# A change to a kernel

A Trainium2 kernel in raw Bass. Each change is traced through the code before it is run; then its result is given, and at the end why.

## The inputs

The reference program's inputs, by name, type and shape:

~~~text
x: float32 [3125, 256]
src: int32 [53125]
dst: int32 [53125]
edge_attr_3: float32 [53125, 3]
edge_type_8: int32 [53125]
L0_gnn_Wl1: float32 [256, 256]
L0_gnn_Wr1: float32 [256, 256]
L0_gnn_att1: float32 [4, 64]
L0_gnn_b1: float32 [256]
L0_gnn_Wl2: float32 [256, 256]
L0_gnn_Wr2: float32 [256, 256]
L0_gnn_att2: float32 [1, 256]
L0_gnn_b2: float32 [256]
L0_ffn_W_fx: float32 [256, 512]
L0_ffn_b_fx: float32 [512]
L0_ffn_W_x: float32 [256, 512]
L0_ffn_b_x: float32 [512]
L0_ffn_W_slice: float32 [64, 64]
L0_ffn_b_slice: float32 [64]
L0_ffn_W_q: float32 [64, 64]
L0_ffn_W_k: float32 [64, 64]
L0_ffn_W_v: float32 [64, 64]
L0_ffn_W_out: float32 [512, 256]
L0_ffn_b_out: float32 [256]
L0_ffn_temperature: float32 [1, 8, 1, 1]
L1_gnn_weight: float32 [8, 256, 256]
L1_gnn_h_bias: float32 [256]
L1_gnn_loop_weight: float32 [256, 256]
L1_ffn_W_gat: float32 [256, 16]
L1_ffn_att_src: float32 [4, 4]
L1_ffn_att_dst: float32 [4, 4]
L1_ffn_b_gat: float32 [16]
L1_ffn_ln_gamma: float32 [16]
L1_ffn_ln_beta: float32 [16]
L1_ffn_W1: float32 [4, 256, 512]
L1_ffn_b1: float32 [4, 512]
L1_ffn_W2: float32 [4, 512, 256]
L1_ffn_b2: float32 [4, 256]
L1_ffn_edge_index: int32 [2, 65536]
L2_gnn_W1: float32 [256, 256]
L2_gnn_b1: float32 [256]
L2_gnn_W2: float32 [256, 256]
L2_gnn_b2: float32 [256]
L2_ffn_router_w: float32 [32, 256]
L2_ffn_router_b: float32 [32]
L2_ffn_W1: float32 [32, 256, 64]
L2_ffn_b1: float32 [32, 64]
L2_ffn_W2: float32 [32, 64, 256]
L2_ffn_b2: float32 [32, 256]
L3_gnn_W: float32 [256, 256]
L3_gnn_a_src: float32 [8, 32]
L3_gnn_a_dst: float32 [8, 32]
L3_gnn_edge_W: float32 [256, 3]
L3_gnn_edge_b: float32 [256]
L3_gnn_bias: float32 [256]
L3_ffn_Wg: float32 [256, 8]
L3_ffn_bg: float32 [8]
L3_ffn_W1: float32 [8, 256, 1024]
L3_ffn_b1: float32 [8, 1024]
L3_ffn_W2: float32 [8, 1024, 256]
L3_ffn_b2: float32 [8, 256]
~~~

## The kernel

This version passes the check below. Parts that the changes do not touch are left out, as marked.

~~~python
from contextlib import ExitStack
import numpy as np
import concourse.bass as bass
from concourse import mybir
F = mybir.dt.float32
BF = mybir.dt.bfloat16
I32 = mybir.dt.int32
U32 = mybir.dt.uint32
ALU = mybir.AluOpType
ACT = mybir.ActivationFunctionType
AX = mybir.AxisListType.X
PE_ENGINE = mybir.EngineType.PE
DVE_ENGINE = mybir.EngineType.DVE
N = 3125
NB = 25
D = 256
LASTP = N - 24 * 128
# ... lines 18 to 23 stand in the diff
        self.n = self.base = 0
    def up(self):
        self.n += 1
        return self.step
    def at(self, k):
        assert k > 0
        return self.first + (self.base + k) * self.step
    def now(self):
        return self.first + self.n * self.step
class Ring:
    def __init__(self, nc, name, size):
        self.slots = [Sem(nc.alloc_semaphore(f"{name}{i}"), 16) for i in range(size)]
    def sem(self, t):
        return self.slots[t % len(self.slots)].sem
    def up(self, t):
        return self.slots[t % len(self.slots)].up()
    def at(self, t):
        s = self.slots[t % len(self.slots)]
        return s.at(t // len(self.slots) + 1)
class Kernel:
# ... lines 44 to 46 left out
        self.idle, self.lasting = [], set()
        self.bounds = {}
        self.edges = ExitStack()
        self.ps = [nc.alloc_psum_tensor(f"ps{i}", [128, 512], F) for i in range(8)]
    def sem(self, name, step=1, lasting=False):
        if name not in self.sems:
            if self.idle and not lasting:
                old = min(self.idle, key=Sem.now)
                self.idle.remove(old)
                self.sems[name] = Sem(old.sem, step, old.now())
            else:
                self.sems[name] = Sem(self.nc.alloc_semaphore(name), step)
            if lasting:
                self.lasting.add(name)
        return self.sems[name]
    def ring(self, name, size):
        if name not in self.rings:
            self.rings[name] = Ring(self.nc, name, size)
        return self.rings[name]
    def begin(self):
        self.idle += [s for name, s in self.sems.items() if name not in self.lasting]
        self.sems = {name: s for name, s in self.sems.items() if name in self.lasting}
        for s in self.sems.values():
            s.base = s.n
        for r in self.rings.values():
            for s in r.slots:
                s.base = s.n
# ... lines 74 to 77 left out
        def sb(n, shape, dt=F):
            return es.enter_context(self.nc.sbuf_tensor(self.nm(n), shape, dt))
        return sb
    def dram(self, name, shape, dt=F):
        return self.nc.dram_tensor(name, shape, dt).ap()
def fence(k):
    nc, met = k.nc, k.sem("fence_met", lasting=True)
    nc.vector.drain().then_inc(met.sem, met.up())
    nc.scalar.drain().then_inc(met.sem, met.up())
    nc.tensor.drain().then_inc(met.sem, met.up())
    nc.sync.drain().then_inc(met.sem, met.up())
    nc.vector.wait_ge(met.sem, met.now())
    nc.scalar.wait_ge(met.sem, met.now())
    nc.tensor.wait_ge(met.sem, met.now())
    nc.sync.wait_ge(met.sem, met.now())
    nc.gpsimd.wait_ge(met.sem, met.now())
def chain(k, op, *args, **kw):
    done = k.sem("vector_step", lasting=True)
    k.nc.vector.wait_ge(done.sem, done.now())
    return op(*args, **kw).then_inc(done.sem, done.up())
def step(k, ins):
    done = k.sem("vector_step", lasting=True)
    return ins.then_inc(done.sem, done.up())
def after_steps(k, engine):
    done = k.sem("vector_step", lasting=True)
    engine.wait_ge(done.sem, done.now())
def bc(ap, shape):
    return ap.to_broadcast(shape)
# ... lines 106 to 109 left out
def mm(k, out, lhsT, rhs, start=True, stop=True):
    return k.nc.tensor.matmul(out, lhsT, rhs, start=start, stop=stop, skip_group_check=True)
# ... lines 112 to 115 left out
def send(k, table, index, in_):
    return k.nc.gpsimd.indirect_dma_start(
        out=table, out_offset=bass.IndirectOffsetOnAxis(ap=index, axis=0), in_=in_, in_offset=None, oob_is_err=False)
class Offsets:
    def __init__(self, k, engine, offs, top):
        self.k, self.engine, self.offs, self.top = k, engine, offs, top
        self.at = None
# ... lines 123 to 130 left out
def constants(k):
    nc = k.nc
    al = nc.alloc_sbuf_tensor
    k.begin()
    k.ident = al("ident", [128, 128], F)
    k.identb = al("identb", [128, 128], BF)
    k.ltri = al("ltri", [128, 128], F)
    k.lmask = al("lmask", [128, 128], F)
    k.ones = al("ones", [128, 128], F)
# ... lines 140 to 143 left out
    k.tiles = al("tiles", [128, 576], F)
    k.pidx = al("pidx", [128, 1], F)
    set_up, made = k.sem("constants_set"), k.sem("constants_made")
    def pool():
        gp = nc.gpsimd
        gp.wait_ge(set_up.sem, set_up.at(2))
        gp.affine_select(out=k.ident[:, :], in_=k.ident[:, :], compare_op=ALU.not_equal, fill=1.0, base=0,
                         pattern=[[-1, 128]], channel_multiplier=1).then_inc(made.sem, made.up())
        gp.affine_select(out=k.ltri[:, :], in_=k.ones[:, :], compare_op=ALU.is_gt, fill=0.0, base=0,
                         pattern=[[1, 128]], channel_multiplier=-1).then_inc(made.sem, made.up())
        gp.affine_select(out=k.lmask[:, :], in_=k.ones[:, :], compare_op=ALU.is_gt, fill=0.0, base=0,
                         pattern=[[-1, 128]], channel_multiplier=1).then_inc(made.sem, made.up())
        gp.iota(k.iof[:, :], pattern=[[1, 128]], base=0, channel_multiplier=0,
                allow_small_or_imprecise_dtypes=True).then_inc(made.sem, made.up())
        gp.iota(k.tiles[:, :], pattern=[[1, 576]], base=0, channel_multiplier=0,
                allow_small_or_imprecise_dtypes=True).then_inc(made.sem, made.up())
        gp.iota(k.pidx[:, :], pattern=[[0, 1]], base=0, channel_multiplier=1,
                allow_small_or_imprecise_dtypes=True).then_inc(made.sem, made.up())
    def vector():
        vec = nc.vector
# ... lines 164 to 174 left out
class Graph:
    def __init__(self, k, name, E, T, TS, bits):
        self.name, self.T, self.bits, self.half = name, T, bits, 64.0 * E
        self.C = (T + 127) // 128
        self.flags = edge_flags_dram(k, name, T, TS)
        self.rows = k.dram(f"dst_rows_{name}", (T * 128,), BF)
        al = k.alloc(k.edges)
        self.st = al(f"st_{name}", [128, 26])
        self.dl = al(f"dl_{name}", [128, T])
        self.src = al(f"src_{name}", [128, T], U32)
# ... lines 185 to 200 left out
class Keys:
    def __init__(self, k, es, graphs):
        sb = k.alloc(es)
        self.pair = [sb(f"keys{i}", [128, 3, 512]) for i in range(2)]
        self.dst = [sb("dst", [128, n]) for n in (416, 512)]
        self.table = k.dram("attr_rows", (128 * 416, 4))
# ... lines 207 to 212 stand in the diff
        self.starts = sb("starts", [128, 52])
        self.last_stored = k.sem("last_rows_stored", 16, lasting=True)
        self.blk = [sb("blk", [128, g.C]) for g in graphs]
        self.blk128 = [sb("blk128", [128, g.C]) for g in graphs]
        self.window = [sb("window", [128, g.C], U32) for g in graphs]
def make_keys(k, e, a):
    nc = k.nc
    vec, act, sp = nc.vector, nc.scalar, nc.sync
    J = 416
    ei = a['L1_ffn_edge_index']
    with ExitStack() as es:
        sb = k.alloc(es)
# ... lines 225 to 227 left out
        at = sb("at", [128, J, 3])
        far, whole, low = sb("far", [128, 512]), sb("whole", [128, 512], I32), sb("low", [128, 512], I32)
        head = sb("head", [128, 512], I32)
        first = sb("first", [128, 3])
        cleared, loaded = k.sem("edges_cleared"), k.sem("edges_loaded", 16)
        loaded_n, loaded_at = k.sem("second_edges_loaded", 16), k.sem("attrs_loaded", 16)
# ... lines 234 to 258 left out
        def joined(key, bits):
# ... lines 260 to 300 left out
def start_nodes(k, a, x):
# ... lines 302 to 306 left out
    def sync():
# ... lines 308 to 311 left out
        nc.sync.dma_start(x[0:LASTP, 24 * D:], a['x'][3072:N, :]).then_inc(k.nodes_loaded.sem, k.nodes_loaded.up())
# ... lines 313 to 319 left out
def sort_keys(k, e, m, n):
    nc = k.nc
    vec, act, pe = nc.vector, nc.scalar, nc.tensor
    done = k.sem("vector_step", lasting=True)
    with ExitStack() as es:
        sb = k.alloc(es)
# ... lines 326 to 333 left out
        si = sb("si", [128, 26], I32)
        begin, count = sb("begin", [128, 26]), sb("count", [128, 25])
# ... lines 336 to 341 stand in the diff
                at = turns[i][0]
                for g in range(3):
                    pe.wait_ge(done.sem, steps[g])
                    for c in range(4):
                        ins = pe.transpose(k.ps[3 * (i % 2) + g][:, 128 * c:128 * c + 128],
                                           e.pair[at][:, g, 128 * c:128 * c + 128], k.ident[:, :])
                    ins.then_inc(turned.sem, turned.up())
                if i == 0:
                    pe.wait_ge(signed.sem, signed.at(52))
                    mm(k, k.ps[6][:, 0:52], k.ones[:, :], e.signs[:, :]).then_inc(summed.sem, summed.up())
        def scalar():
# ... lines 353 to 358 left out
            for i in range(1, 14, 2):
                act.wait_ge(turned.sem, turned.at(3 * i + 2))
                act.copy(e.pair[turns[i][1]][:, 1, :], k.ps[4][:, :]).then_inc(kept.sem, kept.up())
# ... lines 362 to 377 left out
        def turned_merges(i, at, d):
            turns.append((at, 1 - at))
            to, steps = [], []
            for g in range(4):
                if g < 3 and (i % 2 == 0 or g != 1):
                    vec.wait_ge(turned.sem, turned.at(3 * i + g + 1))
                    out, bank = e.pair[1 - at][:, g, :], k.ps[3 * (i % 2) + g]
# ... lines 385 to 473 left out
        def sync():
# ... lines 475 to 480 stand in the diff
        scalar()
        fence(k)
def place_keys(k, e, m, n):
    nc = k.nc
    vec, act, pe, gp, sp = nc.vector, nc.scalar, nc.tensor, nc.gpsimd, nc.sync
    graphs = (m, n)
    with ExitStack() as es:
        sb = k.alloc(es)
        k.begin()
        keys = [sb("keys", [128, g.C, 128], I32) for g in (m, m, n)]
        hi, own = sb("hi", [128, 5, 128], I32), sb("own", [128, 5, 128], I32)
        match = sb("match", [128, 5, 128])
        dl = [sb("dl", [128, g.C, 128]) for g in graphs]
        dlb = [sb("dlb", [128, g.C, 128], BF) for g in graphs]
        flags = [sb("flags", [128, g.C, 128]) for g in graphs]
        low = sb("low", [128, 5, 128], I32)
        src, typ, ids, src_n = (sb("low", [128, c, 128]) for c in (4, 4, 4, 5))
        stored = [k.sem(f"keys_stored{i}", 16) for i in range(3)]
        fetched = k.ring("keys_fetched", 3).slots
# ... lines 500 to 509 stand in the diff
                sp.wait_ge(flagged.sem, flagged.at(j + 1))
                store(g.flags[128:128 + 128 * g.T], g, flags[j])
            sp.wait_ge(e.rows_stored.sem, e.rows_stored.now())
            sp.wait_ge(lists_stored.sem, lists_stored.at(8))
        def store(dram, g, rows):
            whole, rest = 128 * 128 * (g.C - 1), g.T - 128 * (g.C - 1)
            sp.dma_start(dram[0:whole].rearrange("(c p j) -> p c j", p=128, j=128),
                         rows[:, 0:g.C - 1, :]).then_inc(lists_stored.sem, lists_stored.up())
            sp.dma_start(dram[whole:128 * g.T].rearrange("(p j) -> p j", j=128),
                         rows[0:rest, g.C - 1, :]).then_inc(lists_stored.sem, lists_stored.up())
        def pool():
            gp.wait_ge(e.last_stored.sem, e.last_stored.now())
            for i, j in ((0, 0), (2, 1), (1, 0)):
                gp.wait_ge(stored[i].sem, stored[i].at(1))
                for c in range(graphs[j].C):
                    gather(k, keys[i][:, c, :].bitcast(F), e.sorted[i], e.window[j][:, c:c + 1],
                           513).then_inc(fetched[i].sem, fetched[i].up())
        def places(i, j):
            g = graphs[j]
            C = g.C
            vec.wait_ge(fetched[i].sem, fetched[i].at(C))
# ... lines 531 to 538 left out
            for c in range(C):
                step(k, vec.tensor_scalar(match[:, c, :], own[:, c, :], e.blk[j][:, c:c + 1], None, ALU.is_equal))
            chain(k, vec.scalar_tensor_tensor, out=flags[j][:, :, :], in0=hi[:, 0:C, :], scalar=-FILL,
                  in1=match[:, 0:C, :], op0=ALU.add, op1=ALU.mult)
# ... lines 543 to 549 stand in the diff
            after_steps(k, vec)
            vec.tensor_copy(src[:, :, :], low[:, 0:4, :]).then_inc(split.sem, split.up())
            vec.wait_ge(split.sem, split.at(2))
            chain(k, vec.tensor_scalar, low[:, 0:4, :], keys[0][:, :, :], 7, None, ALU.bitwise_and)
# ... lines 554 to 560 left out
            vec.tensor_copy(src_n[:, :, :], low[:, :, :]).then_inc(split.sem, split.up())
            vec.wait_ge(split.sem, split.at(5))
            vec.wait_ge(fetched[1].sem, fetched[1].at(4))
            chain(k, vec.tensor_scalar, low[:, 0:4, :], keys[1][:, :, :], 65535, None, ALU.bitwise_and)
            after_steps(k, vec)
            vec.tensor_copy(ids[:, :, :], low[:, 0:4, :]).then_inc(split.sem, split.up())
            for i, out in enumerate((m.dl, m.src, k.xtyp, n.dl, n.src, k.ids)):
                vec.wait_ge(turned.sem, turned.at(i + 1))
                bank, T = banks[i], out.shape[1]
                vec.tensor_copy(out[:, 0:min(T, 512)], k.ps[bank][:, 0:min(T, 512)])
                if T > 512:
                    vec.tensor_copy(out[:, 512:T], k.ps[bank + 1][:, 0:T - 512])
        banks = (0, 1, 2, 3, 5, 7)
        def scalar():
            for j in range(2):
# ... lines 576 to 585 stand in the diff
        pool()
        vector()
# ... lines 588 to 590 left out
def gather_attrs(k, n=None):
    gp, ring = k.nc.gpsimd, k.attr_ring
    end = k.T if n is None else k.attrs_begun + n
    for t in range(k.attrs_begun, end):
        if t >= len(ring.slots):
# ... lines 596 to 601 stand in the diff
            engine.wait_ge(s.sem, s.now())
def tile_blocks(k, T, st, blk, offsets):
    vec, pe = k.nc.vector, k.nc.tensor
    halves = [(0, min(T, 512))] + ([(512, T)] if T > 512 else [])
    with ExitStack() as es:
        sb = k.alloc(es)
        first = sb("first", [24, 24])
        col = sb("col", [24, 1])
        above = sb("above", [24, T])
# ... lines 611 to 632 left out
def both_graphs(k, a, x):
    m = Graph(k, "m", 53248 // 128, 440, 448, 15)
    n = Graph(k, "n", 512, 536, 544, 12)
    al = k.alloc(k.edges)
    k.T, k.T2, k.second = m.T, n.T, n
    k.TS, k.TS2 = 448, 544
    k.degree = al("degree", [128, NB])
    k.blk = al("blk_m", [128, m.T])
    offs = al("offs_m", [97, m.T], I32)
    k.off256, k.off768, k.off24, k.off265 = (offs[32 * i:32 * i + 1, :] for i in range(4))
    k.dlA, k.xsrc = m.dl, m.src
    k.xtyp = al("xtyp", [128, m.T], U32)
# ... lines 645 to 650 stand in the diff
        start_nodes(k, a, x)
        sort_keys(k, e, m, n)
        place_keys(k, e, m, n)
# ... lines 654 to 659 stand in the diff
    nc = k.nc
    d = k.dram(f"dsts_{name}", (128 * (TS + 2),))
# ... lines 662 to 664 left out
        cleared, stored = k.sem("edges_cleared"), k.sem("sentinels_stored", 16)
# ... lines 666 to 678 left out
def to_rows(k, src, C, dram, dt=F):
    nc = k.nc
    with ExitStack() as es:
        buf = k.alloc(es)("rows", [128, 4, 128], dt)
        k.begin()
        turned, kept, stored = k.sem("turned"), k.sem("turn_kept"), k.ring("rows_stored", 4)
# ... lines 685 to 711 left out
def seg_softmax(k, L, H, C, T, flags, M=None):
    nc = k.nc
    vec, act, pe, sp = nc.vector, nc.scalar, nc.tensor, nc.sync
    Q, J = H * C, T // C
# ... lines 716 to 722 left out
        sb = k.alloc(es)
# ... lines 724 to 728 left out
        ends = sb("ends", [128, n])
        first, last = sb("first", [128, n]), begins
# ... lines 731 to 734 left out
        side = ends[0:1, 0:256].rearrange("p (a b) -> p a b", a=2)
        cc = sb("cc", [128, 2])
        loaded = k.sem("softmax_loaded", 16)
        turned, kept, gated = k.sem("turned"), k.sem("turn_kept"), k.sem("row_gates_made")
        scanned, ends_turned = k.sem("scanned"), k.sem("scan_ends_turned")
        joined, carried, maxima = k.sem("carries_joined"), k.sem("carries_turned"), k.sem("maxima_made")
# ... lines 741 to 881 left out
    vec, act, pe = nc.vector, nc.scalar, nc.tensor
    x3 = x.rearrange("p (b c) -> p b c", b=NB)
    o3 = out.rearrange("p (b c) -> p b c", b=NB)
    pairs = [(b, min(2, NB - b)) for b in range(0, NB, 2)]
    with ExitStack() as es:
        sb = k.alloc(es)
# ... lines 888 to 892 left out
        var_made, root_made, scales_made = k.sem("variance_made"), k.sem("root_made"), k.sem("scales_made")
        normed_v, normed_a = k.sem("rows_normed_v"), k.sem("rows_normed_a")
        turned, kept_v, kept_a = k.sem("turned"), k.sem("turn_kept_v"), k.sem("turn_kept_a")
# ... lines 896 to 899 left out
        def kept(eng, i):
            if by_vector(i):
                eng.wait_ge(kept_v.sem, kept_v.at(n_vector(i)))
            else:
                eng.wait_ge(kept_a.sem, kept_a.at(i + 1 - n_vector(i)))
# ... lines 905 to 970 left out
def load_row(k, dst, src, loaded):
    k.nc.sync.dma_start(dst[:, :], src.partition_broadcast(128)).then_inc(loaded.sem, loaded.up())
def project_rows(k, xT, w, M, projected, taken, at=0):
# ... lines 974 to 990 left out
def seg_sum(k, T, table, rows, idx, dl, offs, acc, W=D, parts=1, S=8, R=4, begun=False, also=None, meanwhile=None):
    nc = k.nc
    vec, pe, gp = nc.vector, nc.tensor, nc.gpsimd
# ... lines 994 to 996 left out
        sb = k.alloc(es)
# ... lines 998 to 1001 left out
        gathered, summed = k.ring("group_gathered", 6).slots, k.sem("sums_of_group", lasting=True)
        def pool():
            for i in range(G):
                if i >= R:
                    gp.wait_ge(summed.sem, summed.at(i - R + 1))
                for t in range(S * i, S * i + S):
                    gather(k, g[:, t % (R * S), :], table, idx[:, t:t + 1],
                           rows).then_inc(gathered[i % R].sem, gathered[i % R].up())
# ... lines 1010 to 1057 left out
def seg_mean(k, T, table, dl, ex, out, H, kept, W=D, least=1.0e-30, M=None, own=None, x=None):
    nc = k.nc
    vec, act, pe, gp, sp = nc.vector, nc.scalar, nc.tensor, nc.gpsimd, nc.sync
    S, R, V = 4, 4, D + H * (1 if own is None else 2)
# ... lines 1062 to 1068 left out
        sb = k.alloc(es)
# ... lines 1070 to 1075 left out
        both = sb("both", [128, 2, NB, H])
# ... lines 1077 to 1081 left out
        summed, added, cleared = k.sem("group_summed"), k.sem("tile_added"), k.sem("sums_cleared")
# ... lines 1083 to 1094 left out
        def pool():
            if K == S:
                return
            for i in range(G):
                if i >= R:
                    gp.wait_ge(summed.sem, summed.at(i - R + 1))
                for t in range(S * i, S * i + S - K):
                    gather(k, g[:, t % (R * S), 0:W], table, k.xsrc[:, t:t + 1],
                           3200).then_inc(gathered[i % R].sem, gathered[i % R].up())
# ... lines 1104 to 1246 left out
    def __init__(self, k, es, rows, T, done, R=3):
        sb = k.alloc(es)
        self.k, self.rows, self.T, self.done, self.R = k, rows, T, done, R
        self.rowb = sb("rowb", [128, 2, 2048], BF)
        self.oh = sb("ohT", [128, R, 512], BF)
        self.loaded, self.marked = k.ring("dst_rows_loaded", 2), k.sem("dst_marked")
    def load(self):
        sp = self.k.nc.sync
# ... lines 1255 to 1263 left out
        vec, c = self.k.nc.vector, i // 4
# ... lines 1265 to 1274 left out
    vec, act, pe, gp, sp = nc.vector, nc.scalar, nc.tensor, nc.gpsimd, nc.sync
    G = T // 4
    with ExitStack() as es:
        sb = k.alloc(es)
# ... lines 1279 to 1283 left out
        gathered, stored = k.ring("group_gathered", 6).slots, k.ring("pair_stored", 4)
        joined, scaled, relued = k.sem("rows_joined"), k.sem("rows_scaled"), k.sem("leaky_made")
        weighed, summed = k.sem("rows_weighed"), k.sem("heads_summed")
# ... lines 1287 to 1292 left out
        def pool():
            for i in range(G):
                if i >= 4:
                    gp.wait_ge(joined.sem, joined.at(i - 3))
                    gp.wait_ge(stored.sem(i), stored.at(i - 4))
                for t in range(4 * i, 4 * i + 4):
                    gather(k, g[:, t % 16, :], table, k.xsrc[:, t:t + 1],
                           3200).then_inc(gathered[i % 4].sem, gathered[i % 4].up())
# ... lines 1301 to 1395 left out
def gat_tables(k, xT, Wl, Wr, att, bias, xr3, attb, brow, table, h3):
    nc = k.nc
    vec, act, sp = nc.vector, nc.scalar, nc.sync
    with ExitStack() as es:
        sb = k.alloc(es)
# ... lines 1401 to 1404 left out
        loaded, projected, taken = k.sem("weights_loaded", 16), k.sem("projected"), k.sem("projected_kept")
        part_a, part_v = k.sem("parts_kept_a"), k.sem("parts_kept_v")
        stored = k.ring("table_stored", 6)
# ... lines 1408 to 1413 left out
            load_row(k, brow, bias, k.sem("bias_loaded", 16))
# ... lines 1415 to 1419 left out
            sp.wait_ge(k.sem("bias_loaded", 16).sem, k.sem("bias_loaded", 16).at(1))
# ... lines 1421 to 1442 left out
        def scalar():
            for i in range(NB + 1):
                if i < NB:
                    act.wait_ge(projected.sem, projected.at(NB + i + 1))
# ... lines 1447 to 1455 left out
def gat_layer(k, name, xT, Wl, Wr, att, bias, brow, H, acc, x=None, attrs=(0, 0, 0)):
    T, TS = k.T, k.TS
    table = k.dram("xl_" + name, (3200, D))
    kept = k.dram("kept_" + name, (T // 4, 128, 4, D))
    with ExitStack() as es:
        sb = k.alloc(es)
        L = sb("L", [128, H * TS])
        own = sb("own", [128, NB, H])
        with ExitStack() as e2:
# ... lines 1465 to 1468 left out
            gat_tables(k, xT, Wl, Wr, att, bias, xr3, attb, brow, table,
                       acc[:, :].rearrange("p (b c) -> p b c", b=NB))
            gatv2_logits(k, T, table, xr3, attb, H, L[:, :], kept, xT, own[:, :, :], brow, x)
# ... lines 1472 to 1477 stand in the diff
    pe, vec, act = k.nc.tensor, k.nc.vector, k.nc.scalar
    turned, kept_v, kept_a = k.sem("turned"), k.sem("turn_kept_v"), k.sem("turn_kept_a")
    pairs = [(b, min(2, NB - b)) for b in range(0, NB, 2)]
    def n_vector(i):
        return sum(by_vector(q) for q in range(i + 1))
    def tensor():
        for i, (b0, w) in enumerate(pairs):
            if i >= 4 and by_vector(i - 4):
# ... lines 1486 to 1492 stand in the diff
                                       h3[:, b, 128 * c:128 * c + 128], k.ident[:, :])
            ins.then_inc(turned.sem, turned.up())
    def halves(i):
        b0, w = pairs[i]
        return (xT[:, :, 128 * b0:128 * (b0 + w)],
                k.ps[i % 4][:, 0:256 * w].rearrange("p (c n) -> p c n", c=2))
    def keep_v(i):
        if 0 <= i < len(pairs) and by_vector(i):
            vec.wait_ge(turned.sem, turned.at(i + 1))
            to, of = halves(i)
            vec.tensor_copy(to, of).then_inc(kept_v.sem, kept_v.up())
    def keep_a(i):
        if 0 <= i < len(pairs) and not by_vector(i):
            act.wait_ge(turned.sem, turned.at(i + 1))
            to, of = halves(i)
            act.copy(to, of).then_inc(kept_a.sem, kept_a.up())
# ... lines 1509 to 1517 left out
def elu_turned(k, h, brow, xT):
    nc = k.nc
    vec, act = nc.vector, nc.scalar
    h3 = h.rearrange("p (b c) -> p b c", b=NB)
    with ExitStack() as es:
# ... lines 1523 to 1525 left out
        shifted, made = k.sem("positives_kept"), k.sem("rows_made")
        tensor, kept_v, kept_a = turned_pairs(k, h3, made, 1, xT, lambda i: False, 2)
# ... lines 1528 to 1551 left out
def stage_l0_gnn(k, x, a):
    with ExitStack() as es:
        sb = k.alloc(es)
        h = sb("h", [128, NB * D])
        xT = sb("xT", [128, 2, 3200])
        brow = sb("brow", [128, D])
# ... lines 1558 to 1566 left out
    vec, act, pe, sp = nc.vector, nc.scalar, nc.tensor, nc.sync
    with ExitStack() as es:
        sb = k.alloc(es)
# ... lines 1570 to 1575 left out
        bias = sb("bias", [128, 512])
# ... lines 1577 to 1583 left out
        loaded, cleared = k.sem("weights_loaded", 16), k.sem("weights_cleared")
# ... lines 1585 to 1706 left out
    vec, act, pe, sp = nc.vector, nc.scalar, nc.tensor, nc.sync
# ... lines 1708 to 2107 left out
def gate_logits(k, a, T, table, gs, ad3, L, xT, ys):
    nc = k.nc
    vec, act, pe, gp, sp = nc.vector, nc.scalar, nc.tensor, nc.gpsimd, nc.sync
    R, RM, RY, E, HC = 6, 6, 4, 4, 4
# ... lines 2112 to 2140 left out
        def pool():
            for i in range(G):
                if i >= R:
                    gp.wait_ge(cut.sem, cut.at(i - R + 1))
                for t in range(4 * i, 4 * i + 4):
                    gather(k, wide[:, t % (4 * R), :], table, k.xs2[:, t:t + 1],
                           3200).then_inc(gathered[i % R].sem, gathered[i % R].up())
# ... lines 2148 to 2317 left out
def gate_sums(k, T, gs, L, M, acc):
# ... lines 2319 to 2323 left out
    Q = T // 8
# ... lines 2325 to 2469 left out
def stage_l1_ffn(k, x, a):
# ... lines 2471 to 2473 left out
    with ExitStack() as es:
# ... lines 2475 to 2477 left out
        with ExitStack() as e2:
            s2 = k.alloc(e2)
            with ExitStack() as e3:
                xn = k.alloc(e3)("xn", [128, NB * D])
# ... lines 2482 to 2485 left out
            own = s2("own", [128, NB, 4])
# ... lines 2487 to 2500 left out
def degree_roots(k, dinv):
# ... lines 2502 to 2504 left out
    var_made, root_made = k.sem("variance_made"), k.sem("root_made")
    def vector():
        vec.tensor_scalar(dinv[:, :], k.degree[:, :], 1.0, None, ALU.add).then_inc(var_made.sem, var_made.up())
        vec.wait_ge(root_made.sem, root_made.at(1))
        vec.reciprocal(dinv[:, :], dinv[:, :])
    def scalar():
        act.wait_ge(var_made.sem, var_made.at(1))
        act.activation(dinv[:, :], dinv[:, :], ACT.Sqrt).then_inc(root_made.sem, root_made.up())
# ... lines 2513 to 2568 stand in the diff
        sb = k.alloc(es)
# ... lines 2570 to 2580 stand in the diff
                               accum_out=nr[:, b:b + 1]).then_inc(squared.sem, squared.up())
                kept_a(b)
            act.wait_ge(squared.sem, squared.at(NB))
# ... lines 2584 to 2591 stand in the diff
            chain(k, vec.reciprocal, nr[:, :], nr[:, :])
            chain(k, vec.tensor_tensor, scale[:, :], nr[:, :], dinv[:, :], ALU.mult)
        scalar()
        vector()
        tensor()
        fence(k)
def stage_l2_gnn(k, x, a):
    vec = k.nc.vector
    x3 = x.rearrange("p (b c) -> p b c", b=NB)
    with ExitStack() as es:
        sb = k.alloc(es)
        h = sb("h", [128, NB * D])
        h3 = h[:, :].rearrange("p (b c) -> p b c", b=NB)
# ... lines 2605 to 2629 stand in the diff
        k.nc.sync.dma_start(bf[32 * i:32 * i + E, 0, 0:M1], b1).then_inc(loaded.sem, loaded.up())
        k.nc.sync.dma_start(bf[32 * i:32 * i + E, 0, M1:M1 + M2], b2).then_inc(loaded.sem, loaded.up())
# ... lines 2632 to 2639 left out
def store_rows(k, name, x):
    rows = k.dram(name, (3200, D))
    k.rows_stored = k.sem("rows_stored_" + name, 16, lasting=True)
# ... lines 2643 to 2645 left out
def route(k, mf, C, E, T, pos, ohE, offsets, node):
    nc = k.nc
    vec, pe = nc.vector, nc.tensor
    with ExitStack() as es:
# ... lines 2650 to 2666 left out
        rows = sb("rows", [128, NB, 128], BF)
        tiles = sb("tiles", [128, 2, C, T], BF)
# ... lines 2669 to 2829 left out
        def pool():
            for i in range(T):
                if i >= R:
                    gp.wait_ge(turned.sem, turned.at(i - R + 1))
                gather(k, xt[:, i % R, :], xs, node[:, i:i + 1], 3200).then_inc(loaded.sem(i), loaded.up(i))
# ... lines 2835 to 2923 left out
        def pool():
            for u, (b, i) in enumerate(places):
                if u >= 8:
                    gp.wait_ge(added.sem, added.at(u - 7))
                gather(k, back[:, u % 8, :], ys, pos(b, i), rows).then_inc(gathered.sem(u), gathered.up(u))
# ... lines 2929 to 3112 left out
def l3_logits(k, h3, ad3, a32, ew, table, tabs, kept, L, bias, x):
# ... lines 3114 to 3116 left out
    G, Q, NC = T // 4, T // 2, (T + 15) // 16
# ... lines 3118 to 3141 left out
        def pool():
            for i in range(G):
                if i >= 4:
                    wait_small(gp, i - 4)
                for t in (4 * i, 4 * i + 1):
                    gather(k, AS[:, t, :], tabs, k.xsrc[:, t:t + 1], 3200).then_inc(small.sem(i), small.up(i))
                if i >= 8:
                    gp.wait_ge(stored.sem(i), stored.at(i - 8))
                    gp.wait_ge(taken.sem, taken.at(i - 7))
                for t in (4 * i + 2, 4 * i + 3):
                    gather(k, gk[:, i % 8, t % 2, :], table, k.xsrc[:, t:t + 1],
                           3200).then_inc(wide.sem(i), wide.up(i))
# ... lines 3154 to 3216 left out
        def take(i):
            wait_wide(act, i)
            act.copy(AS[:, 4 * i + 2:4 * i + 4, :], gk[:, i % 8, :, D:D + 8]).then_inc(taken.sem, taken.up())
# ... lines 3220 to 3354 left out
        def pool():
            for i in range(T):
                if i >= R:
                    gp.wait_ge(turned.sem, turned.at(i - R + 1))
                gather(k, xt[:, i % R, :], xs, node[:, i:i + 1], 3200).then_inc(loaded.sem(i), loaded.up(i))
# ... lines 3360 to 3539 left out
~~~

## The check

Each version is built for the chip and then run in the instruction-level simulator with its race detector on. The run must end, and the outputs must be finite and agree with the reference within bounds. A version can fail by a data race, a semaphore race, a deadlock, NaN or inf, wrong values, a read of memory that it has not written, or a refusal by the build. The simulator fills memory that was never written with NaN and refuses most reads of bytes that still belong to an earlier tile.

## Change 1, to the kernel above

~~~diff
--- before.py
+++ after.py
@@ -18,6 +18,7 @@
 NEG = -1.0e30
 FILL = -1000.0
 GW = 128
+PADDED = 128 * NB
 class Sem:
     def __init__(self, sem, step, first=0):
         self.sem, self.step, self.first = sem, step, first
@@ -207,6 +208,7 @@
         self.rows = sb("attrs", [128, 416, 4])
         self.rows_stored = k.sem("attr_rows_stored", 16, lasting=True)
         self.sorted = [k.dram(f"sorted{i}", (513, 128)) for i in range(3)]
+        self.zero = sb("zero", [128, PADDED])
         self.last = sb("last", [1, 3, 128], I32)
         self.bias = sb("bias", [128, 26])
         self.signs = sb("signs", [128, 52])
@@ -336,6 +338,7 @@
         tile, window, above = sb("tile", [128, 5]), sb("window", [128, 5]), sb("above", [128, 5, 24])
         signed, summed = k.sem("blocks_signed"), k.sem("signs_summed")
         turned, kept = k.sem("keys_turned"), k.sem("turn_kept")
+        zeroed = k.sem("zeros_made")
         made, turns = [], []
         def tensor():
             for i, steps in enumerate(made):
@@ -475,6 +478,13 @@
             for i in range(3):
                 nc.sync.dma_start(e.sorted[i][512:513, :], e.last[:, i, :].bitcast(F)).then_inc(
                     e.last_stored.sem, e.last_stored.up())
+            nc.sync.wait_ge(zeroed.sem, zeroed.at(1))
+            for c in range(NB):
+                nc.sync.dma_start(k.pairs[128 * c:128 * (c + 1), :], e.zero[:, :]).then_inc(
+                    k.pairs_cleared.sem, k.pairs_cleared.up())
+        def pool():
+            nc.gpsimd.memset(e.zero[:, :], 0.0).then_inc(zeroed.sem, zeroed.up())
+        pool()
         sync()
         vector()
         tensor()
@@ -500,10 +510,27 @@
         split, put = k.sem("keys_split"), k.sem("rows_rounded")
         flagged, lists_stored = k.sem("flags_made"), k.sem("lists_stored", 16)
         turned = k.sem("lists_turned")
+        near = sb("near", [128, 418], I32)
+        pair = sb("pair", [128, 418], I32)
+        pairf = sb("pairf", [128, 418])
+        to, of = sb("to", [128, 416], I32), sb("of", [128, 416], I32)
+        first, last = sb("first", [128, 416]), sb("last", [128, 416])
+        place, start = sb("place", [128, 416]), sb("start", [128, 416])
+        ends, carry = sb("ends", [128, 128]), sb("carry", [128, 1])
+        neighbours = k.sem("neighbours_loaded", 16)
+        ended, joined = k.sem("run_ends_made"), k.sem("run_ends_spread")
         def sync():
             for i in (0, 2, 1):
                 sp.dma_start(e.sorted[i][0:512, :].rearrange("(p c) j -> p (c j)", p=128),
                              e.pair[e.at][:, i, :]).then_inc(stored[i].sem, stored[i].up())
+            sp.wait_ge(stored[0].sem, stored[0].at(1))
+            keys0 = e.sorted[0].rearrange("a j -> (a j)").bitcast(I32)
+            own, above = (keys0[u:u + 53248].rearrange("(p c) -> p c", p=128) for u in (0, 416))
+            sp.dma_start(near[:, 1:417], own).then_inc(neighbours.sem, neighbours.up())
+            sp.dma_start(near[:, 417:418], above[:, 0:1],
+                         allow_slow_non_contiguous=True).then_inc(neighbours.sem, neighbours.up())
+            sp.dma_start(near[1:128, 0:1], own[0:127, 415:416],
+                         allow_slow_non_contiguous=True).then_inc(neighbours.sem, neighbours.up())
             for j, g in enumerate(graphs):
                 sp.wait_ge(put.sem, put.at(j + 1))
                 store(g.rows, g, dlb[j])
@@ -543,7 +570,44 @@
             after_steps(k, vec)
             vec.tensor_scalar(flags[j][:, :, :], flags[j][:, :, :], FILL, None,
                               ALU.add).then_inc(flagged.sem, flagged.up())
+        def pair_counts():
+            dump = float(PADDED * PADDED - 1)
+            step(k, vec.memset(near[0:1, 0:1], 0))
+            step(k, vec.tensor_scalar(carry[:, :], k.pidx[:, :], 416.0, 1.0, ALU.mult, ALU.add))
+            chain(k, vec.tensor_scalar, place[:, :], k.tiles[:, 0:416], carry[:, 0:1], None, ALU.add)
+            vec.wait_ge(neighbours.sem, neighbours.at(3))
+            chain(k, vec.tensor_scalar, pair[:, :], near[:, :], 3, 0xFFFFFF, ALU.arith_shift_right, ALU.bitwise_and)
+            step(k, vec.tensor_scalar(to[:, :], near[:, 1:417], 15, 4095, ALU.arith_shift_right, ALU.bitwise_and))
+            step(k, vec.tensor_scalar(of[:, :], near[:, 1:417], 3, 4095, ALU.arith_shift_right, ALU.bitwise_and))
+            chain(k, vec.tensor_copy, pairf[:, :], pair[:, :])
+            chain(k, vec.memset, pairf[0:1, 0:1], -1.0)
+            chain(k, vec.tensor_tensor, first[:, :], pairf[:, 1:417], pairf[:, 0:416], ALU.not_equal)
+            step(k, vec.tensor_tensor(last[:, :], pairf[:, 1:417], pairf[:, 2:418], ALU.not_equal))
+            chain(k, vec.tensor_tensor, first[:, :], first[:, :], place[:, :], ALU.mult)
+            chain(k, vec.tensor_tensor_scan, start[:, :], e.zero[:, 0:416], first[:, :], 0.0, ALU.add, ALU.max)
+            after_steps(k, vec)
+            vec.tensor_scalar(ends[:, :], k.ident[:, :], start[:, 415:416], None,
+                              ALU.mult).then_inc(ended.sem, ended.up())
+            step(k, vec.scalar_tensor_tensor(out=first[:, :], in0=of[:, :], scalar=float(PADDED), in1=to[:, :],
+                                             op0=ALU.mult, op1=ALU.add))
+            step(k, vec.scalar_tensor_tensor(out=last[:, :], in0=to[:, :], scalar=float(N) - 0.5, in1=last[:, :],
+                                             op0=ALU.is_lt, op1=ALU.mult))
+            chain(k, vec.scalar_tensor_tensor, out=first[:, :], in0=place[:, :], scalar=-1.0, in1=first[:, :],
+                  op0=ALU.mult, op1=ALU.add)
+            chain(k, vec.scalar_tensor_tensor, out=first[:, :], in0=first[:, :], scalar=-dump, in1=last[:, :],
+                  op0=ALU.add, op1=ALU.mult)
+            chain(k, vec.scalar_tensor_tensor, out=first[:, :], in0=place[:, :], scalar=dump, in1=first[:, :],
+                  op0=ALU.add, op1=ALU.add)
+            chain(k, vec.tensor_copy, k.pair_at[:, :], first[:, :])
+            step(k, vec.tensor_tensor(last[:, :], to[:, :], of[:, :], ALU.is_equal))
+            vec.wait_ge(joined.sem, joined.at(1))
+            chain(k, vec.tensor_tensor, ends[:, :], k.ps[7][:, 0:128], k.lmask[:, :], ALU.mult)
+            chain(k, vec.tensor_reduce, carry[:, :], ends[:, :], AX, ALU.max)
+            chain(k, vec.tensor_scalar, start[:, :], start[:, :], carry[:, 0:1], -1.0, ALU.max, ALU.add)
+            chain(k, vec.tensor_tensor, start[:, :], place[:, :], start[:, :], ALU.subtract)
+            chain(k, vec.tensor_tensor, k.pair_count[:, :], start[:, :], last[:, :], ALU.add)
         def vector():
+            pair_counts()
             places(0, 0)
             chain(k, vec.tensor_scalar, low[:, 0:4, :], keys[0][:, :, :], 3, 4095, ALU.arith_shift_right,
                   ALU.bitwise_and)
@@ -576,10 +640,12 @@
                 act.wait_ge(split.sem, split.at((1, 4)[j]))
                 act.copy(dlb[j][:, :, :], dl[j][:, :, :]).then_inc(put.sem, put.up())
         def tensor():
-            for i, of in enumerate((dl[0], src, typ, dl[1], src_n, ids)):
+            pe.wait_ge(ended.sem, ended.at(1))
+            mm(k, k.ps[7][:, 0:128], k.ones[:, :], ends[:, :]).then_inc(joined.sem, joined.up())
+            for i, rows in enumerate((dl[0], src, typ, dl[1], src_n, ids)):
                 pe.wait_ge(split.sem, split.at(i + 1))
-                for c in range(of.shape[1]):
-                    ins = pe.transpose(k.ps[banks[i] + c // 4][:, 128 * (c % 4):128 * (c % 4) + 128], of[:, c, :],
+                for c in range(rows.shape[1]):
+                    ins = pe.transpose(k.ps[banks[i] + c // 4][:, 128 * (c % 4):128 * (c % 4) + 128], rows[:, c, :],
                                        k.ident[:, :])
                 ins.then_inc(turned.sem, turned.up())
         sync()
@@ -596,6 +662,17 @@
             gp.wait_ge(ring.sem(t), ring.slots[t % len(ring.slots)].now())
         gather(k, k.attr[:, t, :], k.attr_rows, k.ids[:, t:t + 1], 53248).then_inc(ring.sem(t), ring.up(t))
     k.attrs_begun = end
+def send_pairs(k, n):
+    gp, ring = k.nc.gpsimd, k.pair_ring
+    if k.pairs_sent == 0:
+        gp.wait_ge(k.pairs_cleared.sem, k.pairs_cleared.now())
+        gp.wait_ge(k.loops_put.sem, k.loops_put.now())
+    table = k.pairs_at_all.rearrange("(a b) -> a b", b=1)
+    for t in range(k.pairs_sent, k.pairs_sent + n):
+        if t >= len(ring.slots):
+            gp.wait_ge(ring.sem(t), ring.slots[t % len(ring.slots)].now())
+        send(k, table, k.pair_at[:, t:t + 1], k.pair_count[:, t:t + 1]).then_inc(ring.sem(t), ring.up(t))
+    k.pairs_sent += n
 def ring_done(k, engine, ring):
     for s in ring.slots:
         if s.n:
@@ -645,6 +722,13 @@
     k.ids = al("ids", [128, m.T], U32)
     k.attr = al("attr", [128, m.T, 4])
     k.m_flags, k.m_rows = m.flags, m.rows
+    k.pair_at = al("pair_at", [128, 416], U32)
+    k.pair_count = al("pair_count", [128, 416])
+    k.pairs_at_all = k.dram("pairs", (PADDED * PADDED + 53248,))
+    k.pairs = k.pairs_at_all[0:PADDED * PADDED].rearrange("(a b) -> a b", b=PADDED)
+    k.pairs_cleared = k.sem("pairs_cleared", 16, lasting=True)
+    k.loops_put = k.sem("loops_put", 16, lasting=True)
+    k.pair_ring, k.pairs_sent = k.ring("pairs_sent", 16), 0
     with ExitStack() as es:
         e = Keys(k, es, (m, n))
         make_keys(k, e, a)
@@ -654,6 +738,10 @@
         k.attr_rows, k.attr_ring, k.attrs_begun = e.table, k.ring("attrs_gathered", 16), 0
         k.begin()
         k.nc.sync.wait_ge(k.nodes_loaded.sem, k.nodes_loaded.now())
+        k.nc.sync.wait_ge(k.pairs_cleared.sem, k.pairs_cleared.now())
+        loops = k.pairs_at_all[0:N * (PADDED + 1)].rearrange("(b p c) -> p b c", b=NB, c=PADDED + 1)
+        k.nc.sync.dma_start(loops[:, :, 0], k.ones[0:N // NB, 0:NB],
+                            allow_slow_non_contiguous=True).then_inc(k.loops_put.sem, k.loops_put.up())
         fence(k)
     tile_blocks(k, m.T, m.st, k.blk, ((256, k.off256), (768, k.off768), (24, k.off24), (265, k.off265)))
 def edge_flags_dram(k, name, T, TS):
@@ -1472,6 +1560,7 @@
         gather_attrs(k, attrs[1])
         M = sb("M", [128, H * TS])
         seg_softmax(k, L[:, :], H, 32 if H == 4 else 112, TS, k.m_flags, M[:, :])
+        send_pairs(k, 208)
         seg_mean(k, T, table, k.dlA, L[:, :], acc[:, :], H, kept, M=M[:, :], own=own[:, :, :], x=x)
         gather_attrs(k, attrs[2])
 def turned_pairs(k, h3, made, n_made, xT, by_vector, late):
@@ -1486,7 +1575,8 @@
                 pe.wait_ge(kept_v.sem, kept_v.at(n_vector(i - 4)))
             if i >= 4 and not by_vector(i - 4):
                 pe.wait_ge(kept_a.sem, kept_a.at(i - 3 - n_vector(i - 4)))
-            pe.wait_ge(made.sem, made.at(n_made * (b0 + w)))
+            if made is not None:
+                pe.wait_ge(made.sem, made.at(n_made * (b0 + w)))
             for c in range(2):
                 for b in range(b0, b0 + w):
                     ins = pe.transpose(k.ps[i % 4][:, 128 * (w * c + b - b0):128 * (w * c + b - b0) + 128],
@@ -2513,56 +2603,90 @@
     vector()
     scalar()
     fence(k)
-def gcn_table(k, xT, W, bias, dinv, brow, table, h3):
-    nc = k.nc
-    vec, act, sp = nc.vector, nc.scalar, nc.sync
+def pair_sums(k, xT, W, scale, h3, take, meanwhile=None):
+    nc = k.nc
+    vec, act, pe, sp = nc.vector, nc.scalar, nc.tensor, nc.sync
+    R = 6
+    first = 13
+    width = 128 * first
     with ExitStack() as es:
         sb = k.alloc(es)
         k.begin()
         w = sb("w", [128, 2, D])
-        loaded, bias_loaded = k.sem("weights_loaded", 16), k.sem("bias_loaded", 16)
-        projected, taken = k.sem("projected"), k.sem("projected_kept")
-        scaled_v, scaled_a = k.sem("rows_scaled_v"), k.sem("rows_scaled_a")
-        stored = k.ring("table_stored", 6)
-        def kept(eng, b):
-            if b % 2 == 0:
-                eng.wait_ge(scaled_v.sem, scaled_v.at(b // 2 + 1))
-            else:
-                eng.wait_ge(scaled_a.sem, scaled_a.at(b // 2 + 1))
+        pairs = sb("pairs", [128, R, width])
+        loaded, projected, scaled = k.sem("weights_loaded", 16), k.sem("projected"), k.sem("rows_scaled")
+        fetched, used = k.ring("pairs_fetched", R), k.sem("pairs_used")
+        summed, taken = k.sem("block_summed"), k.sem("sums_taken")
+        def blocks(half):
+            return range(0, first) if half == 0 else range(first, NB)
+        def slot(b):
+            if b < first:
+                return b // 2, b % 2
+            j = b - first
+            return (7 if j < 2 else j // 2 - 1), j % 2
+        def sums(b):
+            bank, side = slot(b)
+            return k.ps[bank][:, D * side:D * side + D]
+        def projection(s):
+            return k.ps[7][:, D * (s % 2):D * (s % 2) + D]
         def sync():
             load_w(k, w, W, loaded)
-            load_row(k, brow, bias, bias_loaded)
-            for b in range(NB):
-                kept(sp, b)
-                sp.dma_start(table[128 * b:128 * (b + 1), :], h3[:, b, :]).then_inc(stored.sem(b), stored.up(b))
-            for b in range(NB - 6, NB):
-                sp.wait_ge(stored.sem(b), stored.at(b))
-            sp.wait_ge(bias_loaded.sem, bias_loaded.at(1))
+            ring_done(k, sp, k.pair_ring)
+            for i in range(2 * NB):
+                half, s = i // NB, i % NB
+                if i >= R:
+                    sp.wait_ge(used.sem, used.at(i - R + 1))
+                n = 128 * len(blocks(half))
+                sp.dma_start(pairs[:, i % R, 0:n],
+                             k.pairs[128 * s:128 * (s + 1), width * half:width * half + n]
+                             ).then_inc(fetched.sem(i), fetched.up(i))
+        def project(s):
+            if s >= 2:
+                pe.wait_ge(scaled.sem, scaled.at(s - 1))
+            for c in range(2):
+                ins = mm(k, projection(s), xT[:, c, 128 * s:128 * (s + 1)], w[:, c, :], start=(c == 0), stop=(c == 1))
+            ins.then_inc(projected.sem, projected.up())
         def tensor():
-            pe = nc.tensor
             pe.wait_ge(loaded.sem, loaded.at(2))
-            for b in range(NB):
-                if b >= 6:
-                    kept(pe, b - 6)
-                for c in range(2):
-                    ins = mm(k, k.ps[2 + b % 6][:, 0:D], xT[:, c, 128 * b:128 * (b + 1)], w[:, c, :], start=(c == 0),
-                             stop=(c == 1))
-                ins.then_inc(projected.sem, projected.up())
+            project(0)
+            project(1)
+            for i in range(2 * NB):
+                half, s = i // NB, i % NB
+                if half == 0:
+                    pe.wait_ge(scaled.sem, scaled.at(s + 1))
+                pe.wait_ge(fetched.sem(i), fetched.at(i))
+                for b in blocks(half):
+                    bank, side = slot(b)
+                    if half == 1 and s == 0 and side == 0 and bank != 7:
+                        pe.wait_ge(taken.sem, taken.at(2 * bank + 2))
+                    at = 128 * (b - first * half)
+                    ins = mm(k, sums(b), pairs[:, i % R, at:at + 128], h3[:, s, :], start=(s == 0 and side == 0),
+                             stop=(s == NB - 1))
+                    if s == NB - 1 and b != blocks(half)[-1]:
+                        ins.then_inc(summed.sem, summed.up())
+                ins.then_inc(used.sem, used.up())
+                if half == 0 and s + 2 < NB:
+                    project(s + 2)
         def scalar():
-            for b in range(1, NB, 2):
-                act.wait_ge(projected.sem, projected.at(b + 1))
-                act.mul(h3[:, b, :], k.ps[2 + b % 6][:, 0:D], dinv[:, b:b + 1]).then_inc(scaled_a.sem, scaled_a.up())
+            for s in range(NB):
+                act.wait_ge(projected.sem, projected.at(s + 1))
+                act.mul(h3[:, s, :], projection(s), scale[:, s:s + 1]).then_inc(scaled.sem, scaled.up())
         def vector():
-            for b in range(0, NB, 2):
-                vec.wait_ge(projected.sem, projected.at(b + 1))
-                vec.tensor_scalar(h3[:, b, :], k.ps[2 + b % 6][:, 0:D], dinv[:, b:b + 1], None,
-                                  ALU.mult).then_inc(scaled_v.sem, scaled_v.up())
+            if meanwhile is not None:
+                meanwhile()
+            for half in range(2):
+                for j, b in enumerate(blocks(half)):
+                    if b != blocks(half)[-1]:
+                        vec.wait_ge(summed.sem, summed.at(b + 1 - half))
+                    else:
+                        vec.wait_ge(used.sem, used.at(NB * (half + 1)))
+                    take(b, sums(b)).then_inc(taken.sem, taken.up())
         sync()
         tensor()
         scalar()
         vector()
         fence(k)
-def unit_turned(k, h3, dinv, brow, scale, xT):
+def unit_turned(k, h3, dinv, scale, xT):
     nc = k.nc
     vec, act = nc.vector, nc.scalar
     with ExitStack() as es:
@@ -2570,11 +2694,10 @@
         k.begin()
         nr = sb("nr", [128, NB])
         junk = sb("junk", [128, 2, D])
-        made, squared, root_made = k.sem("rows_made"), k.sem("rows_squared"), k.sem("root_made")
-        tensor, kept_v, kept_a = turned_pairs(k, h3, made, 1, xT, lambda i: i % 3 != 2, 2)
+        squared, root_made = k.sem("rows_squared"), k.sem("root_made")
+        tensor, kept_v, kept_a = turned_pairs(k, h3, None, 1, xT, lambda i: i % 3 != 2, 2)
         def scalar():
             for b in range(NB):
-                act.wait_ge(made.sem, made.at(b + 1))
                 if b >= 2:
                     act.wait_ge(squared.sem, squared.at(b - 1))
                 act.activation(junk[:, b % 2, :], h3[:, b, :], ACT.Square,
@@ -2584,8 +2707,6 @@
             act.activation(nr[:, :], nr[:, :], ACT.Sqrt).then_inc(root_made.sem, root_made.up())
         def vector():
             for b in range(NB):
-                vec.scalar_tensor_tensor(out=h3[:, b, :], in0=h3[:, b, :], scalar=dinv[:, b:b + 1], in1=brow[:, :],
-                                         op0=ALU.mult, op1=ALU.add).then_inc(made.sem, made.up())
                 kept_v(b)
             vec.wait_ge(root_made.sem, root_made.at(1))
             step(k, vec.tensor_scalar(nr[:, :], nr[:, :], 1e-12, None, ALU.max))
@@ -2605,25 +2726,28 @@
         xT = sb("xT", [128, 2, 3200])
         dinv = sb("dinv", [128, NB])
         scale = sb("scale", [128, NB])
-        xn = sb("xn", [128, NB * D])
-        brow = sb("brow", [128, D])
-        normed_rows(k, x, xn[:, :], xT)
+        rows = sb("rows", [128, NB * D])
+        rows3 = rows[:, :].rearrange("p (b c) -> p b c", b=NB)
+        brow = [sb("brow", [128, D]) for _ in range(2)]
+        bias_loaded = k.sem("biases_loaded", 16, lasting=True)
+        for i in range(2):
+            load_row(k, brow[i], a[f'L2_gnn_b{i + 1}'], bias_loaded)
+        normed_rows(k, x, rows[:, :], xT)
         degree_roots(k, dinv)
         def residual():
-            step(k, vec.tensor_tensor(x, x, xn[:, :], ALU.add))
-            chain(k, vec.tensor_tensor, x3, x3, bc(brow[:, :].unsqueeze(1), [128, NB, D]), ALU.add)
-        for i in range(2):
-            table = k.dram(f"gcn{i}", (3200, D))
-            gcn_table(k, xT, a[f'L2_gnn_W{i + 1}'], a[f'L2_gnn_b{i + 1}'], scale if i else dinv, brow, table, h3)
-            seg_sum(k, k.T, table, 3200, k.xsrc, k.dlA, k.off256, h, begun=True,
-                    also=residual if i else None)
-            if i == 0:
-                unit_turned(k, h3, dinv, brow, scale, xT)
-        k.begin()
-        for b in range(NB):
-            vec.scalar_tensor_tensor(out=x3[:, b, :], in0=h3[:, b, :], scalar=dinv[:, b:b + 1], in1=x3[:, b, :],
-                                     op0=ALU.mult, op1=ALU.add)
-        fence(k)
+            vec.wait_ge(bias_loaded.sem, bias_loaded.now())
+            step(k, vec.tensor_tensor(x, x, rows[:, :], ALU.add))
+            chain(k, vec.tensor_tensor, x3, x3, bc(brow[1][:, :].unsqueeze(1), [128, NB, D]), ALU.add)
+            after_steps(k, vec)
+        def first_rows(b, sums):
+            return vec.scalar_tensor_tensor(out=rows3[:, b, :], in0=sums, scalar=dinv[:, b:b + 1], in1=brow[0][:, :],
+                                            op0=ALU.mult, op1=ALU.add)
+        def second_rows(b, sums):
+            return vec.scalar_tensor_tensor(out=x3[:, b, :], in0=sums, scalar=dinv[:, b:b + 1], in1=x3[:, b, :],
+                                            op0=ALU.mult, op1=ALU.add)
+        pair_sums(k, xT, a['L2_gnn_W1'], dinv, h3, first_rows, residual)
+        unit_turned(k, rows3, dinv, scale, xT)
+        pair_sums(k, xT, a['L2_gnn_W2'], scale, h3, second_rows)
 def load_split_biases(k, bf, b1, b2, loaded):
     (E, M1), M2 = b1.shape, b2.shape[1]
     for i in range(3):
~~~

### Trace

1. The diff by hunk.
   - `PADDED = 3200`.
   - `Keys` gains `e.zero` [128, 3200].
   - `sort_keys`: Pool memsets `e.zero`; sync stores it 25 times into `k.pairs`, counted on `pairs_cleared`.
   - `place_keys`: new tiles `near` to `carry`; three loads into `near`; `pair_counts`; one matmul into `ps[7]`; loop variable `of` becomes `rows`.
   - `send_pairs` is added.
   - `both_graphs`: `pair_at`, `pair_count`, DRAM `pairs`, lasting semaphores, ring of 16, and a diagonal store.
   - `gat_layer` sends 208 columns.
   - `turned_pairs` accepts `made=None`.
   - `gcn_table` becomes `pair_sums`; `unit_turned` loses its scaling; `stage_l2_gnn` is rewired.

2. Is `e.zero` filled before its stores, and kept until they land? Pool increments `zeroed` on the memset; `nc.sync.wait_ge(zeroed.sem, zeroed.at(1))` precedes them. The 25 stores reach 400 on `pairs_cleared`, and `both_graphs` waits on `k.pairs_cleared.now()` before its fence. Those waits close it. The vector read `e.zero[:, 0:416]` follows the `sort_keys` fence, behind sync's wait on `zeroed`.

3. Does `near` read what has landed? `stored[0].at(1)` precedes the loads. `own` is elements 0..53247. `above[:, 0:1]` ends at 416 + 127·416 = 53248, inside the 65536 just stored. Column 0 of partitions 1..127 comes from the third load, and `near[0:1, 0:1]` from a memset, which is disjoint. The vector engine waits for `neighbours.at(3)`, all three loads. No unwritten byte remains.

4. `pair_counts` has same-engine dependencies, and the Trainium skill's VectorE page says that the drain does not make a read-after-write safe. Each dependent operation is a `chain`, which waits for every earlier `step`. `to` and `of` are both stepped before the chained `pairf`. `last` is first written after a chain that waited for `pairf`. The scan is finished at `after_steps` before `first` is overwritten. `ends` is rewritten only after `joined.at(1)`, when PE has read it. No gap appears.

5. Values: `place` = 416p + c + 1. The scan keeps the latest run start; `lmask` keeps columns j < p; `place - (start - 1)` is the run length, plus one on the diagonal. The index is `of`·3200 + `to` on the last edge of a run, else `place + dump`, from 10240000 to 10293247, within 10240000 + 53248 elements. All are below 2^24, so fp32 holds them exactly. Indices are unique, so no duplicate scatter occurs.

6. The diagonal view has b=25, p=125, c=3201, element r at 3201r; `k.ones[0:125, 0:25]` matches it. It follows the clearing stores, and `send_pairs` waits for both. Two calls of 208 would fill 416 columns; the layer calls are left out. `ring_done(k, sp, k.pair_ring)` precedes the reads of `k.pairs`.

7. `ps[7]` in `place_keys`: the matmul finishes, vector reads it, and only after the later `split` increments do the `ids` transposes write it. `split.at(6)` comes after that read in the vector chain. Closed.

8. `pair_sums` counters. Slot reuse: load i=6 waits `used.at(1)`, load 49 `used.at(44)`. `summed` gets 12 increments in half 0, so block 13 waits for 13 = b+1-1; block 12 waits `used.at(25)`, block 24 `used.at(50)`. Half 1 reopens bank 0 after `taken.at(2)` and bank 4 after `taken.at(10)`. Bank 7 is reopened after `scaled.at(25)`. No cycle is seen.

9. Accumulation bits: at s=0, block 0 starts bank 0 and clears the bits of the whole bank; block 1 has no start and finds clear bits, so it overwrites. Later trips add. In bank 7, each projection completes both c before the next start, which clears bits but not data. The sums are right arithmetically.

10. Can PE write a bank that another engine is reading? `projection(s)` is `k.ps[7][:, D * (s % 2):...]`: both slots lie in one 2 KiB bank. PE issues `project(0)`, whose second matmul raises `projected` to 1, then `project(1)`, which has no wait because s < 2. ACT passes `projected.at(1)` and reads columns 0:256 of bank 7 while PE writes columns 256:512. All four quadrants are shared.

11. The same holds mid-run: `project(7)` follows the s=5 trip, where PE waited `scaled.at(6)`, rows 0..5. Its own wait is `scaled.at(6)` too. ACT may still be reading projection 6, in the other half of bank 7. Nothing orders that read with PE's write.

12. The takes repeat the pattern. On s=24, block 0's matmul raises `summed` to 1 and vector reads bank 0 columns 0:256; PE's next instruction writes block 1 in bank 0 columns 256:512 with no wait. Half 1 does the same with blocks 13 and 14 in bank 7. The Trainium skill's PSUM page states that two engines on one bank and quadrant collide even at disjoint columns, with an error and wrong data, and that guarding belongs to the bank. No printed line provides that guard. Accesses to the same bytes are correctly ordered, so the fault is at bank level only.

13. The stage wiring: `residual` waits for both bias loads, reads `rows`, and ends in `after_steps` before `first_rows` overwrites it. The removed `made` waits in `unit_turned` are replaced by the fence of `pair_sums`. `second_rows` reads `x3` after the earlier fence. These close.

14. The pair buffer is 6·1664·4 = 39936 bytes per partition; the whole total cannot be formed from the printed lines.

15. Weighing: indices, counts and byte-level ordering hold. The first fault met is the ACT read of bank 7 beside PE's unordered `project(1)`, then the takes in banks 0 to 5 and 7. The forecast is a PSUM bank conflict. The remaining doubt is whether the detector judges by bank or by byte; judged by byte, the version would be expected to pass.

Verdict before the run: it fails with a data race (chance of passing: 46 in 100).

### Result

The version failed with a data race.

~~~text
PsumBankConflict: PSUM bank conflict (core 0): Activation READ(ps7) and the earlier PE WRITE(ps7) both use PSUM bank 7, partitions 0-31, and nothing orders them: the earlier instruction is PE instruction #8211 and engine Activation is only synchronized with PE instructions through #8209.
Prior Instruction I-66158 :  PE Matmult out=[dt.float32@ps7_set+256:[[512, 128], [1, 256]]] in=[dt.float32@w_280_set+256:[[512, 128], [1, 256]], dt.float32@xT_270_set+3328:[[6400, 128], [1, 128]]] start_tensor_calc=False stop_tensor_calc=True tile_size=(128, 128) tile_position=(0, 0)  update:S[second_edges_loaded]++1
Current Instruction I-66934 : ACT Activation wait:S[second_edges_loaded]>=513 out=[dt.float32@h_269_set:[[6400, 128], [1, 256]]] in=[dt.float32@ps7_set:[[512, 128], [1, 256]], 0, dt.float32@dinv_271_set:[[25, 128], [1, 1]], 0] func=ActivationFunctionType.Identity  update:S[attrs_put]++1
~~~

## Trying a fix

Step 10 names it: `#8211` is the second matmul of `project(1)`, writing `ps7` from column 256; `Activation` reads columns 0:256, synchronized only through `#8209`, the last matmul of `project(0)`. Steps 11 and 12 hold too, so the takes are mended likewise.

~~~diff
--- before.py
+++ after.py
@@ -2642,6 +2642,6 @@
                              ).then_inc(fetched.sem(i), fetched.up(i))
         def project(s):
-            if s >= 2:
-                pe.wait_ge(scaled.sem, scaled.at(s - 1))
+            if s >= 1:
+                pe.wait_ge(scaled.sem, scaled.at(s))
             for c in range(2):
                 ins = mm(k, projection(s), xT[:, c, 128 * s:128 * (s + 1)], w[:, c, :], start=(c == 0), stop=(c == 1))
@@ -2677,6 +2677,7 @@
             for half in range(2):
                 for j, b in enumerate(blocks(half)):
-                    if b != blocks(half)[-1]:
-                        vec.wait_ge(summed.sem, summed.at(b + 1 - half))
+                    end = blocks(half)[min(j | 1, len(blocks(half)) - 1)]
+                    if end != blocks(half)[-1]:
+                        vec.wait_ge(summed.sem, summed.at(end + 1 - half))
                     else:
                         vec.wait_ge(used.sem, used.at(NB * (half + 1)))
~~~

Each projection now waits for ACT's previous read of bank 7, and each take waits for the last block in its bank: counts 2 to 12, then `used.at(25)`; 14 to 22, then `used.at(50)`. Every awaited increment comes earlier in PE or ACT order, so no cycle arises, and no space is added. The remaining risk is a later fault that the early stop hid, such as wrong values or NaN from padded rows. That leaves a pass likely. Chance of passing: 86 in 100.

The patched version passed the check.

The run confirms that the bank-level order was the fault: with both places ordered the version passes, and the check found nothing further. The patched version was not run on a chip. The patch cures the fault: reads and writes of one bank are now ordered. It gives up PE projecting beside ACT's read, and taking a bank's first block beside its second block's matmul. Neither hunk was tested alone, so no run shows that the take hunk is needed; the need for it is read from the code, as in step 12.

## Why change 1 failed

The deciding rule is stated by the message and by the Trainium skill's PSUM page: accesses by two engines to one bank and quadrant must be ordered even at disjoint columns. Before the change, `gcn_table` gave each projection its own bank, `k.ps[2 + b % 6]`, and PE called `kept(pe, b - 6)` before reusing it.

A chip could be harmed too, where the accesses overlap in time: that page records `PSUM_COLLISION`, with colliding reads mostly wrong.

The trace in hindsight. The forecast before the first run was right, and step 10 decided it. Two steps are worded too widely. In step 4 not every dependent operation is a `chain`: the write of `ends` and the two `step` writes after it rest on `after_steps`. In step 5 the last edge of a run gets `of`·3200 + `to` only where `to` is below N; otherwise it too gets `place + dump`. Recounted: `used.at(44)` for load 49, 12 `summed` increments in half 0, `taken.at(10)` for bank 4, `scaled.at(6)` for `project(7)`, 39936 bytes.

The result settles step 15's doubt: the detector judges by bank. Step 12's takes are a second fault of the same kind, which the failing run did not report. The patched version leaves the `summed` increments as they were and raises the counts waited for. Step 6's two calls of 208 and step 14's total rested on left-out lines.

To carry over. When a change puts two slots into one PSUM bank, check that any two accesses by different engines that share a quadrant of that bank are ordered, whichever columns they touch; waits that guard only the same columns are not enough.
